# A change to a kernel

A Trainium2 kernel in raw Bass. Each change is traced through the code before it is run; then its result is given, and at the end why.

## The inputs

The reference program's inputs, by name, type and shape:

~~~text
x: float32 [8, 96, 64, 64]
L0_conv_ln1_w: float32 [96]
L0_conv_ln1_b: float32 [96]
L0_conv_in_proj_w: float32 [384, 96]
L0_conv_conv_w: float32 [192, 1, 3, 3]
L0_conv_conv_b: float32 [192]
L0_conv_x_proj_w: float32 [4, 38, 192]
L0_conv_dt_projs_w: float32 [4, 192, 6]
L0_conv_dt_projs_b: float32 [4, 192]
L0_conv_A_logs: float32 [4, 192, 16]
L0_conv_Ds: float32 [4, 192]
L0_conv_out_norm_w: float32 [192]
L0_conv_out_norm_b: float32 [192]
L0_conv_out_proj_w: float32 [96, 192]
L0_conv_skip_scale: float32 [96]
L0_conv_skip_scale2: float32 [96]
L0_conv_ln2_w: float32 [96]
L0_conv_ln2_b: float32 [96]
L0_conv_cab1_w: float32 [32, 96, 3, 3]
L0_conv_cab1_b: float32 [32]
L0_conv_cab2_w: float32 [96, 32, 3, 3]
L0_conv_cab2_b: float32 [96]
L0_conv_ca1_w: float32 [3, 96]
L0_conv_ca1_b: float32 [3]
L0_conv_ca2_w: float32 [96, 3]
L0_conv_ca2_b: float32 [96]
L1_attn_Wqkv: float32 [96, 288]
L1_attn_bqkv: float32 [288]
L1_attn_Wff: float32 [96, 96]
L1_attn_bff: float32 [96]
L1_ffn_W1: float32 [384, 96]
L1_ffn_b1: float32 [384]
L1_ffn_W2: float32 [96, 384]
L1_ffn_b2: float32 [96]
~~~

## The kernel

This version passes the check below. Parts that the changes do not touch are left out, as marked.

~~~python
from collections import namedtuple
from contextlib import ExitStack
import concourse.bass as bass
from concourse import mybir
ALU = mybir.AluOpType
ACT = mybir.ActivationFunctionType
F32 = mybir.dt.float32
BF16 = mybir.dt.bfloat16
F16 = mybir.dt.float16
FP8 = mybir.dt.float8e5
B, C, H, W = 8, 96, 64, 64
L = H * W
DI = 192
HALF = DI // 2
N = 16
R = 6
K = 4
WS = 8
XD = R + 2 * N
PT = 512
NT = L // PT
T = 1024
NC = L // T
J = 4
NS = DI * N // 128
PW = W + 2
HEADS = 6
FF = 4 * C
FT = FF // 128
EPS = 1e-5
CREDIT = 64
SEMAPHORES = """
u_made0 u_made1 u_made2 u_made3 u_stored0 u_stored1 u_stored2 u_stored3 x_loaded0 x_loaded1
x_loaded2 x_loaded3 w1_loaded centered z_silu z_stored bias1_ready w1_scaled normed squared rstd
var evacuated projected p1_zeroed log1 convolved w2_loaded pe_dt relu_made wk_loaded y_made
x_dbl_copied dbu y_stored1 y_stored0 exped reduced pe_x w2_cast scanned carried abs_made e_made
w_made ln_made delta_made du_made a_exp a_ready z_loaded0 z_loaded1 w3_loaded w3_ready acc_made
y_loaded0 y_sum13 y_loaded2 y_loaded1 y_sum02 y_loaded3 gated out_made y_normed y_centered
y_squared y_log y_var x1_made out_projected x_normed x_centered x_squared x_log x_var xl_made
cab1_done gelu_made hc_made cab2_done ca_done se_made x2_made t_normed t_centered t_squared t_log
t_var t_copied t_turned gram_added small_act small_pe small_dve t2_made attended xq_made
f_centered f_squared f_log f_var y1_made up_done h8_made o1_made down_done x_rstd y_rstd t_rstd
# ... lines 43 to 48 stand in the diff
def phase_inputs(nc, a):
    with ExitStack() as ctx:
        sb = lambda name, shape, dt=F32: ctx.enter_context(nc.sbuf_tensor(name, shape, dt))
        psum = lambda name, shape: ctx.enter_context(nc.psum_tensor(name, shape, F32))
        S = a.sems
        center, mean = sb("p1_center", [C, C]), sb("p1_mean", [C, C])
        w_in, w_in_ln = sb("p1_w_in", [C, 2 * DI]), sb("p1_w_in_ln", [C, 2 * DI])
# ... lines 56 to 63 stand in the diff
        A = sb("p1_conv", [C, 2, H, W])
# ... lines 65 to 93 stand in the diff
        @block.tensor
        def _(pe):
            pe.wait_ge(S.w1_loaded, done(NW))
            for j in range(4):
# ... lines 98 to 192 stand in the diff
            nc.vector.memset(eps[:, :], EPS).then_inc(S.p1_zeroed, 1)
# ... lines 194 to 232 stand in the diff
        psum = lambda name, shape: ctx.enter_context(nc.psum_tensor(name, shape, F32))
        S = a.sems
        BK = B * K
        a_neg, a_now = sb("a_neg", [128, K, NS]), sb("a_now", [128, NS])
        fold, eye = sb("fold", [128, 32]), sb("eye", [HALF, HALF])
        neg = sb("neg", [HALF + 1, HALF])
        w_x, w_dt, b_dt = sb("w_x", [HALF, 2, XD]), sb("w_dt", [XD, DI]), sb("b_dt", [HALF, 2])
        w_skip = sb("w_skip", [HALF, 2, HALF])
        u = sb("u", [HALF, 2, 2, T])
        xdbl = sb("xdbl", [XD, T])
        E, LG, RL = (sb(n, [HALF, T]) for n in ("E", "LG", "RL"))
        W1 = sb("W1", [HALF + 1, T])
        delta, du = LG, RL
        rep = sb("rep", [128, 2, 2, 3, T])
        BC = sb("BC", [128, 2, 2, 4, T])
        dBu = sb("dBu", [128, 4, T])
        h = sb("h", [128, 2, T])
        hC = sb("hC", [128, 6, T])
        carry = sb("carry", [128, NS])
        y = sb("y", [HALF, 2, T])
        pd = psum("pd", [128, 2, T])
        py, pp = psum("py", [128, T]), psum("pp", [128, T])
        loads = [(a_neg, a.a_log), (fold, a.fold), (eye, a.eye), (neg, a.neg)]
        NW = 16 * len(loads)
        t2 = lambda t: slice(t * PT, (t + 1) * PT)
        rep_loaded = [S.rep_loaded0, S.rep_loaded1]
        bc_loaded = [S.bc_loaded0, S.bc_loaded1, S.bc_loaded2, S.bc_loaded3]
# ... lines 260 to 265 left out
        def carries(bk, c, i):
            return (bk * (NC - 1) + c) * NS + i + 1
        def at(bk, c, i):
            return bk * NC + c + i // NS, i % NS
        block = ctx.enter_context(nc.Block())
        def chunk_loop(eng, body):
            with eng.Fori(0, BK - 1) as bk:
                for c in range(NC):
                    body(bk, c, NC)
            for c in range(NC):
                body(BK - 1, c, NC - 1 - c)
        @block.sync
        def _(sp):
            for dst, src in loads:
                sp.dma_start(dst[:], src[:]).then_inc(S.w2_loaded, 16)
            def load_weights(bk):
                sp.wait_ge(S.pe_dt, done(bk * NC * 2))
                sp.sem_inc(S.passed, 1)
                sp.wait_ge(S.relu_made, done(bk * NC * 2))
                sp.sem_inc(S.passed, 1)
                for dst, src in ((w_x, a.w_x), (w_dt, a.w_dt), (b_dt, a.b_dt)):
                    sp.dma_start(dst[:], src[bk]).then_inc(S.wk_loaded, 16)
            def load_skip(bk):
                sp.wait_ge(S.skipped, done(bk * NC * 2))
                sp.sem_inc(S.passed, 1)
                sp.dma_start(w_skip[:], a.w_skip[bk]).then_inc(S.skip_loaded, 16)
            def load_u(m, s):
                sp.wait_ge(S.skipped, done((m - 1) * 2))
                sp.sem_inc(S.passed, 1)
                sp.wait_ge(S.du_made, done((m - 1) * 2))
                sp.sem_inc(S.passed, 1)
                sp.dma_start(u[:, s, :, :], a.u_flat[m]).then_inc(u_loaded[s], 16)
            def store_bc(m, s):
                sp.wait_ge(S.x_dbl_copied, done(m + 1))
                sp.sem_inc(S.passed, 1)
                for r in range(4):
                    sp.wait_ge(bc_loaded[r], done((m - 1) * 64))
                    sp.sem_inc(S.passed, 1)
                sp.dma_start(a.bc[s], xdbl[R:XD, :]).then_inc(S.bc_stored, 16)
            def load_bc(m, s):
                sp.wait_ge(S.bc_stored, done((m + 1) * 16))
                sp.sem_inc(S.passed, 1)
                sp.wait_ge(S.dbu, done((m - 1) * NS))
                sp.sem_inc(S.passed, 1)
                sp.wait_ge(S.hc_dve, done((m - 1) * 16))
                sp.sem_inc(S.passed, 1)
                sp.wait_ge(S.hc_pool, done((m - 1) * 8))
                sp.sem_inc(S.passed, 1)
# ... lines 314 to 317 left out
            def store_prep(m, half):
                sp.wait_ge(rep_loaded[half], done(m * 64))
                sp.sem_inc(S.passed, 1)
                sp.wait_ge(S.delta_made, done(m * 2 + half + 1))
                sp.sem_inc(S.passed, 1)
                sp.dma_start(a.dd[half, 0], delta[:, :]).then_inc(S.dd_stored, 16)
                sp.wait_ge(S.du_made, done(m * 2 + half + 1))
                sp.sem_inc(S.passed, 1)
                sp.dma_start(a.dd[half, 1], du[:, :]).then_inc(S.dd_stored, 16)
            def load_rep(m, half):
                sp.wait_ge(S.dd_stored, done((m * 2 + half + 1) * 32))
                sp.sem_inc(S.passed, 1)
                sp.wait_ge(S.exped, done((m - 1) * NS + (half + 1) * NS // 2))
                sp.sem_inc(S.passed, 1)
                sp.wait_ge(S.dbu, done((m - 1) * NS + (half + 1) * NS // 2))
                sp.sem_inc(S.passed, 1)
# ... lines 334 to 336 left out
            def store_y(n, half):
                sp.wait_ge(S.y_made, done(n * 2 + half + 1))
                sp.sem_inc(S.passed, 1)
# ... lines 340 to 349 left out
            def body(bk, c, left):
                n, s = bk * NC + c, c % 2
                load_rep(n, 1)
                if left:
                    store_bc(n + 1, 1 - s)
                if c > 0:
                    store_y(n - 1, 1)
                if left:
                    load_bc(n + 1, 1 - s)
                    store_prep(n + 1, 0)
                    load_rep(n + 1, 0)
                store_y(n, 0)
                if left:
                    if left >= 2:
                        load_u(n + 2, s)
                    if c == NC - 2 and left == NC:
                        load_weights(bk + 1)
                    if c == NC - 1:
                        load_skip(bk + 1)
                    store_prep(n + 1, 1)
                if c == NC - 1:
                    store_y(n, 1)
            chunk_loop(sp, body)
            for half in range(2):
                sp.wait_ge(y_stored[half], done(16 * BK * NC))
        @block.tensor
        def _(pe):
            mm = nc.tensor.matmul
            def make_x_dbl(m, s):
                pe.wait_ge(u_loaded[s], done((m - s + 2) * 8))
                pe.wait_ge(S.wk_loaded, done((m // NC + 1) * 48))
# ... lines 381 to 397 left out
            def add_up(m, half):
                pe.wait_ge(S.relu_made, done(m * 2 + half + 1))
                pe.wait_ge(S.w_made, done(m * 2 + half + 1))
                for t in range(2):
                    mm(pp[0:HALF, t2(t)], neg[:, :], W1[:, t2(t)], start=True, stop=False)
                    mm(pp[0:HALF, t2(t)], eye[:, :], E[:, t2(t)], start=False, stop=False)
                    mm(pp[0:HALF, t2(t)], eye[:, :], RL[:, t2(t)], start=False, stop=False)
                pe.wait_ge(S.ln_made, done(m * 2 + half + 1))
                for t in range(2):
                    last = mm(pp[0:HALF, t2(t)], eye[:, :], LG[:, t2(t)], start=False, stop=True)
                last.then_inc(S.added, 1)
            def skip(n, s, half):
                if half == 0:
                    pe.wait_ge(S.skip_loaded, done((n // NC + 1) * 16))
# ... lines 412 to 433 left out
            def body(bk, c, left):
                n, s = bk * NC + c, c % 2
                for j in range(8):
                    if left and j == 0:
                        make_step(n + 1, 0)
                    if left and j == 2:
                        add_up(n + 1, 0)
                    if left and j == 6:
                        add_up(n + 1, 1)
                    if left >= 2 and j == 7:
                        make_x_dbl(n + 2, s)
                    reduce_states(n, j)
                    if j % 4 == 1:
                        skip(n, s, j // 4)
                    if left and j == 3:
                        make_step(n + 1, 1)
            chunk_loop(pe, body)
        @block.scalar
        def _(act):
            go = nc.scalar.activation
            def pick_a(bk):
                act.wait_ge(S.exped, done(bk * NC * NS))
                act.sem_inc(S.passed, 1)
                go(a_now[:, :], a_neg[:, bk % K, :], ACT.Identity).then_inc(S.a_picked, 1)
                act.wait_ge(S.a_picked, done(bk + 1))
            def expo(n, i):
# ... lines 460 to 466 left out
                go(pd[:, i % 2, :], rep[:, half, 0, g, :], ACT.Exp,
                   scale=a_now[:, i:i + 1]).then_inc(S.exped, 1)
            def save_state(bk, c, i):
                half, r, g = where(i)
                n = bk * NC + c
                if g == 2:
                    act.wait_ge(S.scanned, done(n * NS + i + 1))
                    src = h[:, i // 3 % 2, T - 1:T]
                else:
                    act.wait_ge(S.hc_dve, done((n * 8 + i // 3) * 2 + g + 1))
                    src = pd[:, i % 2, T - 1:T]
                go(carry[:, i:i + 1], src, ACT.Identity).then_inc(S.carried, 1)
                if g < 2:
                    act.wait_ge(S.carried, done(carries(bk, c, i)))
            def copy_x_dbl(m):
# ... lines 482 to 484 left out
                go(xdbl[:, :], pp[0:XD, :], ACT.Identity).then_inc(S.x_dbl_copied, 1)
            def absolute(m, half):
                act.wait_ge(S.pe_dt, done(m * 2 + half + 1))
                act.wait_ge(S.added, done(m * 2 + half))
                go(E[:, :], pp[0:HALF, :], ACT.Abs, bias=b_dt[:, half:half + 1]).then_inc(S.abs_made, 1)
            def exp_abs(m, half):
                act.wait_ge(S.abs_made, done(m * 2 + half + 1))
                go(E[:, :], E[:, :], ACT.Exp, scale=-1.0).then_inc(S.e_made, 1)
            def relu(m, half):
                act.wait_ge(S.dd_stored, done((m * 2 + half) * 32))
                go(RL[:, :], pp[0:HALF, :], ACT.Relu, bias=b_dt[:, half:half + 1]).then_inc(S.relu_made, 1)
            def one_plus(m, half):
                act.wait_ge(S.e_made, done(m * 2 + half + 1))
                go(W1[0:HALF, :], E[:, :], ACT.Identity, bias=1.0).then_inc(S.w_made, 1)
            def log(m, half):
                act.wait_ge(S.w_made, done(m * 2 + half + 1))
                act.wait_ge(S.dd_stored, done((m * 2 + half) * 32))
                go(LG[:, :], W1[0:HALF, :], ACT.Ln).then_inc(S.ln_made, 1)
            def copy_delta(m, half):
                act.wait_ge(S.added, done(m * 2 + half + 1))
                act.wait_ge(S.dd_stored, done((m * 2 + half) * 32))
                go(delta[:, :], pp[0:HALF, :], ACT.Identity).then_inc(S.delta_made, 1)
            def copy_y(n, half):
                act.wait_ge(S.reduced, done(n * 8 + half * 4 + 4))
                act.wait_ge(y_stored[half], done(n * 16))
                go(y[:, half, :], py[0:HALF, :], ACT.Identity).then_inc(S.y_made, 1)
            nc.scalar.preload_act_table_set("natural_log_exp_and_others")
            act.wait_ge(S.w2_loaded, done(NW))
            go(a_neg[:, :, :], a_neg[:, :, :], ACT.Exp).then_inc(S.a_exp, 1)
# ... lines 514 to 524 left out
            def body(bk, c, left):
                n = bk * NC + c
                for i in range(NS):
                    if c < NC - 1:
                        save_state(bk, c, i)
                    if left or i + 2 < NS:
                        if c == NC - 1 and i + 2 == NS:
                            pick_a(bk + 1)
                        expo(*at(bk, c, i + 2))
                    if i == 2 and c > 0:
                        copy_y(n - 1, 1)
                    if i == 14:
                        copy_y(n, 0)
                    if left:
                        for step, *which in AT.get(i, ()):
                            step(n + 1, *which)
                if c == NC - 1:
                    copy_y(n, 1)
            chunk_loop(act, body)
        @block.vector
        def _(dve):
            v = nc.vector
            def delta_u(m, s, half):
# ... lines 548 to 551 left out
                v.tensor_tensor(du[:, :], pp[0:HALF, :], u[:, s, half, :], ALU.mult).then_inc(S.du_made, 1)
            def scan(bk, c, i):
                half, r, g = where(i)
                n = bk * NC + c
# ... lines 556 to 559 left out
                if g == 2:
                    dve.wait_ge(S.hc_pool, done(n * 8 + i // 3 - 1))
                    if i >= 6 and c < NC - 1:
                        dve.wait_ge(S.carried, done(carries(bk, c, i - 6)))
                    dst = h[:, i // 3 % 2, :]
                else:
                    dst = pd[:, i % 2, :]
                v.tensor_tensor_scan(dst, pd[:, i % 2, :], dBu[:, i % 4, :], carry[:, i:i + 1] if c else 0.0,
                                     ALU.mult, ALU.add).then_inc(S.scanned, 1)
            def weigh(n, s, i):
# ... lines 570 to 573 left out
                v.tensor_tensor(hC[:, i % 6, :], pd[:, i % 2, :], BC[:, s, 1, r, :], ALU.mult).then_inc(S.hc_dve, 1)
            v.memset(W1[HALF:HALF + 1, :], 1.0).then_inc(S.w2_cast, 1)
            dve.wait_ge(S.a_exp, done(1))
            v.tensor_scalar(a_neg[:, :, :], a_neg[:, :, :], -1.0, None, ALU.mult).then_inc(S.a_ready, 1)
            delta_u(0, 0, 0)
            delta_u(0, 0, 1)
            def body(bk, c, left):
                n, s = bk * NC + c, c % 2
                for i in range(NS):
                    scan(bk, c, i)
                    if where(i)[2] < 2:
                        weigh(n, s, i)
                    if i == 12 and left:
                        delta_u(n + 1, 1 - s, 0)
                    if i == 23 and left:
                        delta_u(n + 1, 1 - s, 1)
            chunk_loop(dve, body)
        @block.gpsimd
        def _(pool):
            def drive(bk, c, i):
# ... lines 594 to 601 left out
                nc.gpsimd.tensor_tensor(dBu[:, i % 4, :], rep[:, half, 1, g, :], BC[:, s, 0, r, :],
                                        ALU.mult).then_inc(S.dbu, 1)
            def weigh(n, s, i):
# ... lines 605 to 607 left out
                nc.gpsimd.tensor_tensor(hC[:, i % 6, :], h[:, i // 3 % 2, :], BC[:, s, 1, r, :],
                                        ALU.mult).then_inc(S.hc_pool, 1)
            for i in range(3):
                drive(0, 0, i)
            def body(bk, c, left):
                n = bk * NC + c
                for j in range(8):
                    if not (not left and j == 7):
                        for i in range(3 * j + 3, 3 * j + 6):
                            drive(bk, c, i)
                    weigh(n, c % 2, 3 * j + 2)
            chunk_loop(pool, body)
def phase_outputs(nc, a):
    with ExitStack() as ctx:
        sb = lambda name, shape, dt=F32: ctx.enter_context(nc.sbuf_tensor("p3_" + name, shape, dt))
        S = a.sems
        center, mean = sb("center", [C, C]), sb("mean", [C, C])
# ... lines 625 to 636 left out
        eps = sb("eps", [C, 1])
# ... lines 638 to 641 left out
        ACC = sb("acc", [HALF, 2, L])
        X = sb("x", [C, L])
        XL = sb("xl", [C, PW, PW])
        G3 = sb("g3", [C, PW, W])
        hc_image = sb("hc_image", [C + 1, L])
        HC, TN = hc_image[0:C, :], hc_image
        Z = sb("z", [HALF, 2, 2, PT])
        SQ, RS, YN = sb("sq", [HALF, 2, 2 * PT]), sb("rs", [HALF, 2, PT]), sb("yn", [HALF, 2, 2, PT])
        SQ1, RS1, XN = sb("sq1", [C, 2, PT]), sb("rs1", [C, 2, PT]), sb("xn", [C, 2, PT])
# ... lines 651 to 653 left out
        XQ, Y1, H8 = sb("xq", [C, 2, PT], FP8), sb("y1", [128, FT, PT], F16), sb("h8", [128, FT, PT], FP8)
        O1 = sb("o1", [C, PT], F16)
        ps = ctx.enter_context(nc.psum_tensor("p3_ps", [128, 8, PT], F32))
        loads = [(center, a.center), (mean, a.mean), (center2, a.center2), (mean2, a.mean2), (head_mask, a.head_mask),
# ... lines 658 to 663 left out
        tile = lambda t: slice(t * PT, (t + 1) * PT)
        f_bank = (1, 7)
        z_loaded = [S.z_loaded0, S.z_loaded1]
        x_loaded, out_stored = [S.x3_loaded0, S.x3_loaded1], [S.out_stored0, S.out_stored1]
        def batch_loop(eng, body):
            with eng.Fori(0, B - 1) as b:
                body(b, True)
            body(B - 1, False)
        block = ctx.enter_context(nc.Block())
        @block.sync
        def _(sp):
            for dst, src in loads:
                sp.dma_start(dst if dst is w1_f or dst is w2_f else dst[:], src[:]).then_inc(S.w3_loaded, 16)
            sp.wait_ge(S.w3_ready, done(9))
            def load_y(b, h, k, slot, sem):
                sp.dma_start(Y[:, slot, :].rearrange("p (c t) -> p c t", c=NC),
# ... lines 680 to 689 left out
            def load_x(b, g):
                sp.wait_ge(out_stored[g], done(b * 64))
                sp.dma_start(X[:, g * 4 * PT:(g + 1) * 4 * PT], a.x[b, :, g * 4 * PT:(g + 1) * 4 * PT]) \
                  .then_inc(x_loaded[g], 16)
# ... lines 694 to 698 left out
            def body(b, more):
                if more:
                    load_y_first(b + 1, 0)
                for t in range(NT):
                    sp.wait_ge(S.gated, done(b * NT + t - 1))
                    sp.dma_start(Z[:, t % 2, :, :], a.zs[b, :, :, tile(t)]).then_inc(z_loaded[t % 2], 16)
                if more:
                    load_y_last(b + 1, 0)
                    load_y_first(b + 1, 1)
                    load_y_last(b + 1, 1)
                for g in range(2):
                    for t in range(4 * g, 4 * g + 4):
                        sp.wait_ge(S.out_made, done(b * NT + t + 1))
                        sp.dma_start(a.out[b, :, tile(t)], X[:, tile(t)]).then_inc(out_stored[g], 16)
                    if more:
                        load_x(b + 1, g)
            batch_loop(sp, body)
            for g in range(2):
                sp.wait_ge(out_stored[g], done(64 * B))
        @block.tensor
        def _(pe):
# ... lines 720 to 722 left out
            def body(b, more):
                def center_y(t):
# ... lines 725 to 727 left out
                    for out_half in range(2):
                        for in_half in range(2):
                            src = ACC[0:HALF, in_half, tile(t)].rearrange("p (w i j) -> p i w j", w=WS, i=WS)
                            last = mm(ps[0:HALF, t % 2 * 2 + out_half, :], center2[:, int(in_half != out_half), :],
                                      src, start=(in_half == 0), stop=(in_half == 1))
# ... lines 733 to 741 left out
                def project(t):
                    n = b * NT + t
                    pe.wait_ge(S.gated, done(n + 1))
                    pe.wait_ge(S.x1_made, done(n))
                    for half in range(2):
                        last = mm(ps[0:C, 5, :], w_out[:, half, :], YN[:, t % 2, half, :],
                                  start=(half == 0), stop=(half == 1))
                    last.then_inc(S.out_projected, 1)
# ... lines 750 to 755 left out
                def var_x(t):
# ... lines 757 to 759 left out
                    mm(ps[0:C, 7, :], mean[:, :], SQ1[:, t % 2, :], start=True, stop=True).then_inc(S.x_var, 1)
# ... lines 761 to 856 left out
                def var_f(t):
# ... lines 858 to 860 left out
                    mm(ps[0:C, 2, :], mean[:, :], SQ1[:, t % 2, :], start=True, stop=True).then_inc(S.f_var, 1)
                def up(t):
# ... lines 863 to 865 left out
                    pe.sem_inc(S.passed, 1)
# ... lines 867 to 869 left out
                def down(t):
# ... lines 871 to 873 left out
                    pe.sem_inc(S.passed, 1)
# ... lines 875 to 891 left out
        def _(act):
# ... lines 893 to 895 left out
            def rstd(n, bank, dst, width, log, ready):
                go(dst, ps[0:width, bank, :], ACT.Ln, bias=eps[0:width, :]).then_inc(log, 1)
                act.wait_ge(log, done(n + 1))
                go(dst, dst, ACT.Exp, scale=-0.5).then_inc(ready, 1)
            def body(b, more):
                nc.scalar.preload_act_table_set("natural_log_exp_and_others")
                for i in range(NT + 3):
                    n = b * NT + i
                    if i < NT:
                        act.wait_ge(S.y_centered, done(n + 1))
                        act.wait_ge(S.y_var, done(n - 1))
                        go(SQ[:, i % 2, :].rearrange("p (h t) -> p h t", h=2),
                           ps[0:HALF, i % 2 * 2:i % 2 * 2 + 2, :], ACT.Square).then_inc(S.y_squared, 1)
# ... lines 909 to 916 left out
                    if 2 <= i <= NT + 1:
                        act.wait_ge(S.x_centered, done(n - 1))
                        act.wait_ge(S.x_var, done(n - 3))
                        go(SQ1[:, i % 2, :], ps[0:C, 6, :], ACT.Square).then_inc(S.x_squared, 1)
                    if i >= 3:
                        act.wait_ge(S.x_normed, done(n - 2))
                        t = i - 3
                        go(XL[:, 1 + t * WS:1 + (t + 1) * WS, 1:1 + W],
                           XN[:, t % 2, :].rearrange("p (r c) -> p r c", r=WS), ACT.Identity,
                           scale=ln_w[:, :], bias=ln_b[:, :]).then_inc(S.xl_made, 1)
                for t in range(NT):
                    g, j = divmod(t, 4)
                    act.wait_ge(S.cab1_done, done(b * 2 + g + 1))
                    src = ps[32 * j:32 * j + 32, g, :].rearrange("p (r c) -> p r c", r=WS)
                    for dx in range(3):
                        lo, hi = max(0, 1 - dx), min(W, W + 1 - dx)
                        go(G3[32 * dx:32 * dx + 32, 1 + t * WS:1 + (t + 1) * WS, lo:hi],
                           src[:, :, lo + dx - 1:hi + dx - 1], ACT.Gelu,
                           bias=cab1_b[32 * j:32 * j + 32, :]).then_inc(S.gelu_made, 1)
# ... lines 936 to 940 left out
                go(hidden[:, :], ps[0:3, 4, 0:1], ACT.Relu, scale=1.0 / L, bias=ca1_b[:, :]).then_inc(S.se_made, 1)
                act.wait_ge(S.ca_done, done(b * 2 + 2))
                go(att[:, :], ps[0:C, 4, 1:2], ACT.Sigmoid, bias=ca2_b[:, :]).then_inc(S.se_made, 1)
                nc.scalar.preload_act_table_set("natural_log_exp_and_others")
                for i in range(NT + 1):
                    n = b * NT + i
                    if i < NT:
                        act.wait_ge(S.t_centered, done(n + 1))
                        act.wait_ge(S.t_var, done(n - 1))
                        go(SQ1[:, i % 2, :], ps[0:C, i % 2, :], ACT.Square).then_inc(S.t_squared, 1)
                    if i >= 1:
                        act.wait_ge(S.t_turned, done(n))
                        act.wait_ge(S.gram_added, done(n - 2))
                        go(tok[:, (i - 1) % 2, :], ps[:, 4 + (i - 1) % 2, 0:4 * (C + 1)],
                           ACT.Identity).then_inc(S.t_copied, 1)
# ... lines 956 to 960 left out
                go(gram[:, :], ps[0:C + 1, 6, 0:C + 1], ACT.Identity).then_inc(S.small_act, 1)
                act.wait_ge(S.small_pe, done(b * 4 + 1))
                go(gk[:, 0:C], ps[0:C + 1, 7, 0:C], ACT.Identity).then_inc(S.small_act, 1)
# ... lines 964 to 984 left out
        def _(dve):
# ... lines 986 to 1010 left out
            def body(b, more):
# ... lines 1012 to 1092 left out
        def _(pool):
# ... lines 1094 to 1103 left out
            def body(b, more):
                for t in range(NT):
                    n = b * NT + t
                    pool.wait_ge(S.y_scaled, done(n * 2 + 2))
                    pool.wait_ge(z_loaded[t % 2], done((b * 4 + t // 2 + 1) * 16))
                    nc.gpsimd.tensor_tensor(YN[:, t % 2], YN[:, t % 2], Z[:, t % 2], ALU.mult) \
                        .then_inc(S.gated, 1)
                if more:
                    for h in range(2):
                        add_directions(b + 1, h)
# ... lines 1114 to 1128 left out
def kernel(**inputs):
# ... lines 1130 to 1136 left out
    eye = np.eye(C, dtype=np.float32)
# ... lines 1138 to 1141 left out
    arrays = dict(
        x=f(i["x"].reshape(B, C, L)),
        center=eye - np.float32(1 / C), mean=np.full((C, C), 1 / C, np.float32),
        w_in=f(i["in_proj_w"].T), ln1_w=f(i["ln1_w"][:, None]), ln1_b=f(i["ln1_b"][:, None]),
        conv_w=f(i["conv_w"].reshape(2, HALF, 9).transpose(1, 0, 2)), conv_b=half(i["conv_b"]),
# ... lines 1147 to 1188 left out
~~~

## The check

Each version is built for the chip and then run in the instruction-level simulator with its race detector on. The run must end, and the outputs must be finite and agree with the reference within bounds. A version can fail by a data race, a semaphore race, a deadlock, NaN or inf, wrong values, a read of memory that it has not written, or a refusal by the build. The simulator fills memory that was never written with NaN and refuses most reads of bytes that still belong to an earlier tile.

## Change 1, to the kernel above

~~~diff
--- before.py
+++ after.py
@@ -43,6 +43,7 @@
 f_rstd bias_ready y_scaled xs_made o2_made y2_made passed u_loaded0 u_loaded1 skip_loaded
 bc_stored bc_loaded0 bc_loaded1 bc_loaded2 bc_loaded3 dd_stored rep_loaded0 rep_loaded1 a_picked
 skipped added hc_dve hc_pool out_stored0 out_stored1 x3_loaded0 x3_loaded1
+conv_pe x_loaded4 x_loaded5 x_loaded6 x_loaded7
 """
 def done(count):
     return count + CREDIT
@@ -56,8 +57,9 @@
         ln_w, ln_b = sb("p1_ln_w", [C, 1]), sb("p1_ln_b", [C, 1])
         proj_bias = sb("p1_proj_bias", [C, 4])
         conv_w, conv_b = sb("p1_conv_w", [C, 2, 9]), sb("p1_conv_b", [C, 2])
+        eye, diag = sb("p1_eye", [C, C]), sb("p1_diag", [C, 2, 9, C])
         eps = sb("p1_eps", [C, 1])
-        X = sb("p1_x", [C, 4, PT])
+        X = sb("p1_x", [C, NT, PT])
         SQ, RS, XN = sb("p1_sq", [C, 2, PT]), sb("p1_rs", [C, 2, PT]), sb("p1_xn", [C, 2, PT])
         P = sb("p1_image", [C, 2, PW, PW])
         Z = sb("p1_z", [C, 2, L])
@@ -65,29 +67,62 @@
         U = sb("p1_u", [C, K, L])
         pc = psum("p1_pc", [C, 2, PT])
         pv = psum("p1_pv", [C, 2, PT])
-        po = psum("p1_po", [C, 4, PT])
+        po = psum("p1_po", [C, 2, PT])
+        pz = psum("p1_pz", [C, 2, PT])
         u_made = [S.u_made0, S.u_made1, S.u_made2, S.u_made3]
         u_stored = [S.u_stored0, S.u_stored1, S.u_stored2, S.u_stored3]
-        x_loaded = [S.x_loaded0, S.x_loaded1, S.x_loaded2, S.x_loaded3]
+        x_loaded = [S.x_loaded0, S.x_loaded1, S.x_loaded2, S.x_loaded3,
+                    S.x_loaded4, S.x_loaded5, S.x_loaded6, S.x_loaded7]
         loads = [(center, a.center), (mean, a.mean), (w_in, a.w_in), (ln_w, a.ln1_w), (ln_b, a.ln1_b),
-                 (conv_w, a.conv_w), (conv_b, a.conv_b)]
+                 (conv_w, a.conv_w), (conv_b, a.conv_b), (eye, a.eye)]
         NW = 16 * len(loads)
+        STRIPS, TAPS, LAG = 4, 9, 5
+        ROWS = H // STRIPS
+        TILES = 2 * (STRIPS - 1)
+        STEPS = TILES // 2 * TAPS + LAG
+        OPS = TILES * TAPS
+        def strip(q):
+            return ROWS if q == 1 else ROWS * q - 1, H if q == STRIPS - 1 else ROWS * q + ROWS - 1
+        def strip_of(t):
+            return min((WS * t + WS) // ROWS, STRIPS - 1)
+        def convolved(m, tap):
+            s = m // 2 * TAPS + tap
+            if m % 2 == 0:
+                return s + 1 + max(s - LAG, 0)
+            return min(s + LAG, TILES // 2 * TAPS - 1) + 1 + s + 1
         block = ctx.enter_context(nc.Block())
+        def batch_loop(eng, body):
+            body(0, True, True)
+            with eng.Fori(1, B - 1) as b:
+                body(b, False, True)
+            body(B - 1, False, False)
         @block.sync
         def _(sp):
             for dst, src in loads:
                 sp.dma_start(dst[:], src[:]).then_inc(S.w1_loaded, 16)
-            with sp.Fori(0, B) as b:
+            def load_x(b):
                 for t in range(NT):
-                    sp.wait_ge(S.centered, done(b * NT + t + 1 - 4))
-                    sp.dma_start(X[:, t % 4, :], a.x[b, :, t * PT:(t + 1) * PT]).then_inc(x_loaded[t % 4], 16)
+                    sp.wait_ge(S.centered, done((b - 1) * NT + t + 1))
+                    sp.sem_inc(S.passed, 1)
+                    sp.dma_start(X[:, t, :], a.x[b, :, t * PT:(t + 1) * PT]).then_inc(x_loaded[t], 16)
+            def store_u(b, h):
+                for k in (0, 1, 2, 3):
+                    sp.wait_ge(u_made[k], done((b * 2 + h + 1) * (NT if k < 2 else 1)))
+                    sp.sem_inc(S.passed, 1)
+                    sp.dma_start(a.u[b, k, :, :, h, :].rearrange("c p t -> p c t"),
+                                 U[:, k, :].rearrange("p (c t) -> p c t", c=NC)).then_inc(u_stored[k], 16)
+            def body(b, first, more):
+                if more:
+                    load_x(b + 1)
+                if not first:
+                    store_u(b - 1, 1)
                 sp.wait_ge(S.z_silu, done(b + 1))
+                sp.sem_inc(S.passed, 1)
                 sp.dma_start(a.zs[b], Z[:, :, :]).then_inc(S.z_stored, 16)
-                for h in range(2):
-                    for k in (0, 2, 1, 3):
-                        sp.wait_ge(u_made[k], done((b * 2 + h + 1) * (NT if k < 2 else 1)))
-                        sp.dma_start(a.u[b, k, :, :, h, :].rearrange("c p t -> p c t"),
-                                     U[:, k, :].rearrange("p (c t) -> p c t", c=NC)).then_inc(u_stored[k], 16)
+                store_u(b, 0)
+            load_x(0)
+            batch_loop(sp, body)
+            store_u(B - 1, 1)
             sp.wait_ge(S.z_stored, done(16 * B))
             for k in range(K):
                 sp.wait_ge(u_stored[k], done(16 * B * 2))
@@ -98,95 +133,142 @@
                 last = nc.tensor.matmul(po[:, 0, j:j + 1], w_in[:, j * C:(j + 1) * C], ln_b[:, :],
                                         start=True, stop=True)
             last.then_inc(S.bias1_ready, 1)
-            pe.wait_ge(S.w1_scaled, done(2))
-            with pe.Fori(0, B) as b:
-                def centre(t):
-                    n = b * NT + t
-                    pe.wait_ge(x_loaded[t % 4], done((b * 2 + t // 4 + 1) * 16))
-                    pe.wait_ge(S.normed, done(n - 1))
-                    nc.tensor.matmul(pc[:, t % 2, :], center[:, :], X[:, t % 4, :],
-                                     start=True, stop=True).then_inc(S.centered, 1)
-                def variance(t):
-                    n = b * NT + t
-                    pe.wait_ge(S.squared, done(n + 1))
-                    pe.wait_ge(S.rstd, done(n - 1))
-                    nc.tensor.matmul(pv[:, t % 2, :], mean[:, :], SQ[:, t % 2, :],
-                                     start=True, stop=True).then_inc(S.var, 1)
-                def project(t):
-                    n = b * NT + t
-                    pe.wait_ge(S.normed, done(n + 1))
-                    for j in range(4):
-                        pe.wait_ge(S.evacuated, done((n - 1) * 4 + j + 1))
-                        nc.tensor.matmul(po[:, j, :], w_in_ln[:, j * C:(j + 1) * C], XN[:, t % 2, :],
-                                         start=True, stop=True).then_inc(S.projected, 1)
-                centre(0)
+            pe.wait_ge(S.w1_scaled, done(20))
+            def centre(b, t):
+                n = b * NT + t
+                pe.wait_ge(x_loaded[t], done((b + 1) * 16))
+                pe.wait_ge(S.normed, done(n - 1))
+                nc.tensor.matmul(pc[:, t % 2, :], center[:, :], X[:, t, :],
+                                 start=True, stop=True).then_inc(S.centered, 1)
+            def variance(b, t):
+                n = b * NT + t
+                pe.wait_ge(S.squared, done(n + 1))
+                pe.wait_ge(S.rstd, done(n - 1))
+                nc.tensor.matmul(pv[:, t % 2, :], mean[:, :], SQ[:, t % 2, :],
+                                 start=True, stop=True).then_inc(S.var, 1)
+            def project(b, t):
+                n = b * NT + t
+                pe.wait_ge(S.normed, done(n + 1))
+                for j in range(4):
+                    pe.wait_ge(S.evacuated, done(n * 4 + j - 1))
+                    nc.tensor.matmul(po[:, j % 2, :], w_in_ln[:, j * C:(j + 1) * C], XN[:, t % 2, :],
+                                     start=True, stop=True).then_inc(S.projected, 1)
+            def convolve(b, h):
+                pe.wait_ge(S.evacuated, done((b * NT + 2) * 4 + h + 1))
+                for k in range(2):
+                    pe.wait_ge(u_made[k], done((b * 2 + h - 1) * NT + 2))
+                for tap in range(TAPS):
+                    for t in range(2):
+                        top = t * WS + tap // 3
+                        op = nc.tensor.matmul(pz[:, t, :], diag[:, h, tap, :],
+                                              P[:, h, top:top + WS, tap % 3:tap % 3 + W],
+                                              start=(tap == 0), stop=(tap == TAPS - 1))
+                        if tap == TAPS - 1:
+                            op.then_inc(S.conv_pe, 1)
+            def norm(b, with_convolution):
+                centre(b, 0)
                 for t in range(NT):
                     if t + 1 < NT:
-                        centre(t + 1)
-                    variance(t)
+                        centre(b, t + 1)
+                    if t == 0 and with_convolution:
+                        convolve(b - 1, 1)
+                    variance(b, t)
                     if t > 0:
-                        project(t - 1)
-                project(NT - 1)
+                        project(b, t - 1)
+                project(b, NT - 1)
+            def body(b, first, more):
+                convolve(b, 0)
+                if more:
+                    norm(b + 1, True)
+                else:
+                    convolve(b, 1)
+            norm(0, False)
+            batch_loop(pe, body)
         @block.scalar
         def _(act):
             act.wait_ge(S.bias1_ready, done(1))
             nc.scalar.copy(proj_bias[:, :], po[:, 0, 0:4]).then_inc(S.w1_scaled, 1)
-            act.wait_ge(S.w1_scaled, done(2))
+            act.wait_ge(S.w1_scaled, done(20))
             act.wait_ge(S.p1_zeroed, done(2))
-            with act.Fori(0, B) as b:
+            def square(b, t):
+                n = b * NT + t
+                act.wait_ge(S.centered, done(n + 1))
+                act.wait_ge(S.var, done(n - 1))
+                nc.scalar.activation(SQ[:, t % 2, :], pc[:, t % 2, :], ACT.Square).then_inc(S.squared, 1)
+            def rstd(b, t):
+                n = b * NT + t
+                act.wait_ge(S.var, done(n + 1))
+                act.wait_ge(S.normed, done(n - 1))
+                nc.scalar.activation(RS[:, t % 2, :], pv[:, t % 2, :], ACT.Ln,
+                                     bias=eps[:, :]).then_inc(S.log1, 1)
+                act.wait_ge(S.log1, done(n + 1))
+                nc.scalar.activation(RS[:, t % 2, :], RS[:, t % 2, :], ACT.Exp,
+                                     scale=-0.5).then_inc(S.rstd, 1)
+            def evacuate(b, t):
+                n = b * NT + t
+                for j in range(4):
+                    if j == 1:
+                        q = strip_of(t) if t > 0 else 0
+                        if q == 0:
+                            act.wait_ge(S.conv_pe, done(b * 4))
+                        else:
+                            act.wait_ge(S.convolved, done((b - 1) * OPS + convolved(2 + q, TAPS - 1)))
+                    act.wait_ge(S.projected, done(n * 4 + j + 1))
+                    if j < 2:
+                        dst = P[:, j, 1 + t * WS:1 + (t + 1) * WS, 1:1 + W]
+                        src = po[:, j % 2, :].rearrange("p (r c) -> p r c", r=WS)
+                    else:
+                        dst, src = Z[:, j - 2, t * PT:(t + 1) * PT], po[:, j % 2, :]
+                    nc.scalar.activation(dst, src, ACT.Identity,
+                                         bias=proj_bias[:, j:j + 1]).then_inc(S.evacuated, 1)
+            def norm(b):
                 nc.scalar.preload_act_table_set("natural_log_exp_and_others")
-                def square(t):
-                    n = b * NT + t
-                    act.wait_ge(S.centered, done(n + 1))
-                    act.wait_ge(S.var, done(n - 1))
-                    nc.scalar.activation(SQ[:, t % 2, :], pc[:, t % 2, :], ACT.Square).then_inc(S.squared, 1)
-                def rstd(t):
-                    n = b * NT + t
-                    act.wait_ge(S.var, done(n + 1))
-                    act.wait_ge(S.normed, done(n - 1))
-                    nc.scalar.activation(RS[:, t % 2, :], pv[:, t % 2, :], ACT.Ln,
-                                         bias=eps[:, :]).then_inc(S.log1, 1)
-                    act.wait_ge(S.log1, done(n + 1))
-                    nc.scalar.activation(RS[:, t % 2, :], RS[:, t % 2, :], ACT.Exp,
-                                         scale=-0.5).then_inc(S.rstd, 1)
-                def evacuate(t):
-                    n = b * NT + t
-                    for j in range(4):
-                        act.wait_ge(S.projected, done(n * 4 + j + 1))
-                        if j < 2:
-                            dst = P[:, j, 1 + t * WS:1 + (t + 1) * WS, 1:1 + W]
-                            src = po[:, j, :].rearrange("p (r c) -> p r c", r=WS)
-                        else:
-                            dst, src = Z[:, j - 2, t * PT:(t + 1) * PT], po[:, j, :]
-                        nc.scalar.activation(dst, src, ACT.Identity,
-                                             bias=proj_bias[:, j:j + 1]).then_inc(S.evacuated, 1)
-                square(0)
+                act.wait_ge(S.z_stored, done(b * 16))
+                square(b, 0)
                 for t in range(NT):
                     if t + 1 < NT:
-                        square(t + 1)
-                    rstd(t)
-                    if t == 1:
-                        act.wait_ge(S.convolved, done(b * NT * 18))
-                        act.wait_ge(S.z_stored, done(b * 16))
+                        square(b, t + 1)
+                    rstd(b, t)
                     if t > 0:
-                        evacuate(t - 1)
-                evacuate(NT - 1)
+                        evacuate(b, t - 1)
+                evacuate(b, NT - 1)
+            def silu_z(b):
                 act.wait_ge(S.evacuated, done((b + 1) * NT * 4))
                 nc.scalar.activation(Z[:, :, :], Z[:, :, :], ACT.Silu).then_inc(S.z_silu, 1)
-                for h in range(2):
-                    act.wait_ge(S.convolved, done((b + 1) * NT * 18 - 1 + h))
-                    for k in range(2):
-                        act.wait_ge(u_stored[k], done((b * 2 + h) * 16))
-                        act.wait_ge(u_made[k + 2], done(b * 2 + h))
-                        for t in range(NT):
-                            rows = A[:, h, t * WS:(t + 1) * WS, :]
-                            if k == 0:
-                                dst = U[:, 0, t * PT:(t + 1) * PT].rearrange("p (w i j) -> p i w j", w=WS, i=WS)
-                                src = rows.rearrange("p i (w j) -> p i w j", j=WS)
-                            else:
-                                dst = U[:, 1, :].rearrange("p (w g j i) -> p g w j i", w=WS, g=WS, j=WS)[:, t]
-                                src = rows.rearrange("p i (w j) -> p w j i", j=WS)
-                            nc.scalar.activation(dst, src, ACT.Silu, bias=conv_b[:, h:h + 1]).then_inc(u_made[k], 1)
+            def silu_u(b, h, k, t):
+                if t == 0:
+                    act.wait_ge(u_stored[k], done((b * 2 + h) * 16))
+                    act.wait_ge(u_made[k + 2], done(b * 2 + h))
+                if t < 2:
+                    act.wait_ge(S.conv_pe, done((b * 2 + h) * 2 + t + 1))
+                    rows = pz[:, t, :].rearrange("p (i w) -> p i w", i=WS)
+                else:
+                    act.wait_ge(S.convolved, done(b * OPS + convolved(3 * h + strip_of(t) - 1, TAPS - 1)))
+                    rows = A[:, h, t * WS:(t + 1) * WS, :]
+                if k == 0:
+                    dst = U[:, 0, t * PT:(t + 1) * PT].rearrange("p (w i j) -> p i w j", w=WS, i=WS)
+                    src = rows.rearrange("p i (w j) -> p i w j", j=WS)
+                else:
+                    dst = U[:, 1, :].rearrange("p (w g j i) -> p g w j i", w=WS, g=WS, j=WS)[:, t]
+                    src = rows.rearrange("p i (w j) -> p w j i", j=WS)
+                nc.scalar.activation(dst, src, ACT.Silu, bias=conv_b[:, h:h + 1]).then_inc(u_made[k], 1)
+            def silu_half(b, h):
+                for k in range(2):
+                    for t in range(2):
+                        silu_u(b, h, k, t)
+                for k in range(2):
+                    for t in range(2, NT):
+                        silu_u(b, h, k, t)
+            def body(b, first, more):
+                silu_half(b, 0)
+                if more:
+                    norm(b + 1)
+                silu_half(b, 1)
+                if more:
+                    silu_z(b + 1)
+            norm(0)
+            silu_z(0)
+            batch_loop(act, body)
         @block.vector
         def _(dve):
             nc.vector.memset(P[:, :, :, :], 0.0).then_inc(S.p1_zeroed, 1)
@@ -194,39 +276,53 @@
             dve.wait_ge(S.w1_loaded, done(NW))
             nc.vector.tensor_scalar(w_in_ln[:, :], w_in[:, :], ln_w[:, 0:1], None,
                                     ALU.mult).then_inc(S.w1_scaled, 1)
-            with dve.Fori(0, B) as b:
-                def normalise(t):
-                    n = b * NT + t
-                    dve.wait_ge(S.rstd, done(n + 1))
-                    dve.wait_ge(S.projected, done((n - 1) * 4))
-                    nc.vector.tensor_tensor(XN[:, t % 2, :], pc[:, t % 2, :], RS[:, t % 2, :],
-                                            ALU.mult).then_inc(S.normed, 1)
-                def convolve(t):
-                    top, end = max(WS * t - 1, 0), H if t == NT - 1 else WS * t + WS - 1
-                    dve.wait_ge(S.evacuated, done((b * NT + t + 1) * 4))
-                    if t == 0:
-                        dve.wait_ge(S.u_made0, done(b * 2 * NT))
-                        dve.wait_ge(S.u_made1, done(b * 2 * NT))
-                    for tap in range(9):
-                        for h in range(2):
-                            src = P[:, h, top + tap // 3:end + tap // 3, tap % 3:tap % 3 + W]
-                            if tap == 0:
-                                op = nc.vector.tensor_scalar(A[:, h, top:end], src, conv_w[:, h, 0:1], None, ALU.mult)
-                            else:
-                                dve.wait_ge(S.convolved, done((b * NT + t) * 18 + tap * 2 + h - 1))
-                                op = nc.vector.scalar_tensor_tensor(A[:, h, top:end], src, conv_w[:, h, tap:tap + 1],
-                                                                    A[:, h, top:end], ALU.mult, ALU.add)
-                            op.then_inc(S.convolved, 1)
-                for t in range(NT):
-                    normalise(t)
-                    if t > 0:
-                        convolve(t - 1)
-                convolve(NT - 1)
-                for h in range(2):
+            for h in range(2):
+                for tap in range(TAPS):
+                    nc.vector.tensor_scalar(diag[:, h, tap, :], eye[:, :], conv_w[:, h, tap:tap + 1], None,
+                                            ALU.mult).then_inc(S.w1_scaled, 1)
+            def normalise(b, t):
+                n = b * NT + t
+                dve.wait_ge(S.rstd, done(n + 1))
+                dve.wait_ge(S.projected, done((n - 1) * 4))
+                nc.vector.tensor_tensor(XN[:, t % 2, :], pc[:, t % 2, :], RS[:, t % 2, :],
+                                        ALU.mult).then_inc(S.normed, 1)
+            def convolve(b, m, tap):
+                h, q = m // 3, m % 3 + 1
+                top, end = strip(q)
+                src = P[:, h, top + tap // 3:end + tap // 3, tap % 3:tap % 3 + W]
+                if tap == 0:
+                    dve.wait_ge(S.evacuated, done((b * NT + 2 * q + 1) * 4 + h + 1))
                     for k in range(2):
-                        dve.wait_ge(u_made[k], done((b * 2 + h + 1) * NT))
-                        dve.wait_ge(u_stored[k + 2], done((b * 2 + h) * 16))
-                        nc.vector.tensor_copy(U[:, k + 2, :], U[:, k, ::-1]).then_inc(u_made[k + 2], 1)
+                        dve.wait_ge(u_made[k], done((b * 2 + h - 2) * NT + 2 * q + 2))
+                    op = nc.vector.tensor_scalar(A[:, h, top:end], src, conv_w[:, h, 0:1], None, ALU.mult)
+                else:
+                    dve.wait_ge(S.convolved, done(b * OPS + convolved(m, tap - 1)))
+                    op = nc.vector.scalar_tensor_tensor(A[:, h, top:end], src, conv_w[:, h, tap:tap + 1],
+                                                        A[:, h, top:end], ALU.mult, ALU.add)
+                op.then_inc(S.convolved, 1)
+            def reverse(b, h, k):
+                dve.wait_ge(u_made[k], done((b * 2 + h + 1) * NT))
+                dve.wait_ge(u_stored[k + 2], done((b * 2 + h) * 16))
+                nc.vector.tensor_copy(U[:, k + 2, :], U[:, k, ::-1]).then_inc(u_made[k + 2], 1)
+            def body(b, first, more):
+                for s in range(STEPS):
+                    if s < STEPS - LAG:
+                        convolve(b, s // TAPS * 2, s % TAPS)
+                    if s >= LAG:
+                        convolve(b, (s - LAG) // TAPS * 2 + 1, (s - LAG) % TAPS)
+                    if s in (1, 3, 5, 7):
+                        normalise(b, 4 + s // 2)
+                    if s in (11, 13) and not first:
+                        reverse(b - 1, 1, (s - 11) // 2)
+                    if s in (21, 23):
+                        reverse(b, 0, (s - 21) // 2)
+                    if s in (24, 26, 28, 30) and more:
+                        normalise(b + 1, (s - 24) // 2)
+            for t in range(4):
+                normalise(0, t)
+            batch_loop(dve, body)
+            for k in range(2):
+                reverse(B - 1, 1, k)
 def phase_scan(nc, a):
     with ExitStack() as ctx:
         sb = lambda name, shape, dt=F32: ctx.enter_context(nc.sbuf_tensor(name, shape, dt))
~~~

### Trace

**Step 1. The hunks in order.**
- Semaphore list: adds `conv_pe` and `x_loaded4..7`.
- Buffers: adds `eye` and `diag`. `X` grows to 8 tiles, `po` shrinks to 2 banks, and `pz` takes 2 banks.
- Helpers: `strip`, `strip_of`, `convolved` and `batch_loop`.
- SP: `load_x` runs a batch ahead, and `store_u(b-1, 1)` moves into the next batch.
- PE: `po` alternates on `j % 2`. `convolve` does rows 0..15 into `pz`. `norm(b+1)` runs inside body b.
- ACT: new waits before the `P` writes, `silu_half` reads `pz` or `A`, and `norm(b+1)` sits between the halves.
- DVE: 18 `diag` ops, two interleaved convolution streams, and `normalise` and `reverse` placed by step.

**Step 2. Space.** Bytes per partition:
- center, mean, w_in and w_in_ln: 3840
- eye 384, diag 6912, X 16384
- SQ, RS and XN: 12288
- P 34848, Z 32768, A 32768, U 65536
- small tensors: 108

The total is 205836, against about 212992 usable, so 7156 remain. PSUM is 2+2+2+2 = 8 banks, exactly full. `[C, 2, PT]` in fp32 gives one 2 KiB bank per slot, so no group straddles two banks.

**Step 3. Start-up.** `w1_scaled` receives 1 (ACT copy) + 1 (`w_in_ln`) + 18 (`diag`) = 20, which both waits ask for. `eye` is in `loads`, so `NW` covers it before DVE reads it. `eye` and `a.eye` are 96 by 96. Each `diag[:, h, tap, :]` is diagonal, so using it as lhsT multiplies channel p by `conv_w[p]`. The bias matmul's use of `po` bank 0 is read before 20 is reached.

**Step 4. Is the counting function `convolved` right?** `TILES` = 6, `STEPS` = 27+5 = 32, `OPS` = 54. In step s the even op comes first. Before it lie s even ops and max(s-5, 0) odd ones, giving `s + 1 + max(s - LAG, 0)`. For an odd strip with index s, issued in step s+5, min(s+5, 26)+1 evens and s+1 odds are out. m=5, tap 8 gives 27+27 = 54, matching the total. m=3 ends at 41, m=4 at 48.

**Step 5. Do the strips cover the image with the right inputs?** Strips are 16..30, 31..46 and 47..63, and PE does 0..15. Strip 1 reads padded rows 16..32, image rows 15..31, last in tile 3; its wait is 3·4+h+1. Strip 2 needs image row 47 (tile 5), and strip 3 needs tile 7; the waits give `2q+1` = 5 and 7. PE reads up to image row 16, tile 2, matching `(b * NT + 2) * 4 + h + 1`. Padding is zeroed before `evacuated` can move, through ACT's `p1_zeroed` wait.

**Step 6. Reads of `A`.** `strip_of(t)` for t=2..7 is 1,2,2,3,3,3. Tile 3 (rows 24..31) needs strips 1 and 2. m=0 ends at step 8 and m=1 at 13; for h=1, m=3 ends at step 22 and m=4 at 26. Tile 5 waits for strip 3, which ends after strip 2 in both halves. Overwriting `A` waits `u_made[k]` at `(b*2+h-2)*NT + 2q+2`: tiles through 3, 5 and 7 of the previous batch's same half, both k.

**Step 7. Can ACT overwrite `P` while it is still read?** For j=0 there is no printed wait. `norm(b+1)` follows `silu_half(b, 0)`, whose waits include `conv_pe` for both tiles and m=2's last tap, so all readers of `P[:, 0]` are past. For j=1, tile 0 waits `conv_pe` at 4b, all of PE's previous batch. Tiles 1 and 2 wait m=3, tiles 3 and 4 m=4, tiles 5..7 m=5. Strip 1 touches tiles 1..3, strip 2 tiles 3..5, strip 3 tiles 5..7. Each last reader is named.

**Step 8. PSUM slots.** `po`: projection (n, j) reuses the bank of two projections earlier, index 4n+j-2, and waits 4n+j-1. That is exact across a tile edge too. `pz`: half number 2b+h waits `u_made[k]` at `(b*2+h-1)*NT + 2` for both k, hence after ACT's four reads. The two interleaved tap groups lie in different banks, so one `start=True` cannot clear the other's bits. The Trainium skill's PSUM page makes that clearing per bank and quadrant. `conv_pe` rides on the last tap of each tile; the TensorE page says matmuls complete in program order.

**Step 9. DMA slots.** `load_x(b+1)` waits `centered` at `b*NT + t + 1` before reusing `X[:, t]`, and that centre had waited the earlier load; each `x_loaded[t]` therefore has one DMA in flight. `U[k]` is rewritten after `u_stored[k]` at (2b+h)·16 and after the reverse, through `u_made[k + 2]`. `Z` is rewritten after the new `z_stored` wait at the head of `norm`. `batch_loop` covers 0, 1..6, 7, and the last `store_u(B - 1, 1)` makes 16 stores per k.

**Step 10. Does batch 0 stall?** DVE issues normalise 0..3, then m=0 asks `evacuated` 13. ACT's tile 3 evacuation follows `square(5)`; `centre(5)` needs `normed` 4, which is available. m=1 at step 5 asks 21: `centre(7)` needs 6, supplied by normalise 5 at step 3. m=2 at step 9 asks 29, after normalise 7 at step 7.

**Step 11. A middle batch, b.** ACT's `silu_half(b, 0)` waits `store_u(b-1, 1)` and `reverse(b-1, 1)`. DVE reaches the latter at steps 11 and 13, needing `silu_half(b-1, 1)`, earlier on ACT. SP's `load_x(b+1)` needs only batch b's centres, fed by steps 1..7. `norm(b+1)` needs `z_stored` for b, which SP issues after those reverses.

Normalise 0 of b+1 at step 24 needs variance, behind PE's `convolve(b, 1)`, which needs ACT's already issued half 0. Normalise 3 at step 30 needs projection of tile 1, thus tile 1's j=1 evacuation, waiting m=3 (step 22). m=4 and m=5 are required only by tiles 3 and 5, whose evacuations are needed by DVE in the next body. No cycle appears.

**Step 12. The last batch.** PE does `convolve(7, 0)` then `convolve(7, 1)`. The latter waits ACT's first `pz` reads, which depend on the former only. `store_u(7, 0)` needs the reverses of steps 21 and 23, and then ACT may write half 1. DVE's closing reverses follow `silu_half(7, 1)`; all end.

**Step 13. Legality.** The tap operand is `[96, 8, 64]`, 512 moving columns into one bank. Phase three already gives matmul a multi-dimensional rhs with a flat output. ACT reads `pz` in fp32 with strides, which is permitted. DVE's paired SBUF operands all start at partition 0.

**Step 14. Weighing.** No fault was reached. The riskiest new access is ACT's `P[:, 1]` write for the next batch while DVE still convolves half 1. It is closed by `act.wait_ge(S.convolved, done((b - 1) * OPS + convolved(2 + q, TAPS - 1)))` together with the tile 0 `conv_pe` wait. What remains is unseen builder behaviour. The forecast is a pass.

Verdict before the run: it passes the check (chance of passing: 87 in 100).

### Result

The version passed the check. It also gave the right result on a Trainium2 chip.

## Why change 1 passed

A near version failed with a semaphore race:

~~~text
SemaphoreRace: Activation (I-1151) waits for semaphore $117 w1_scaled >= 66, which can be met by DVE (I-1976) (incremented it to 65), DVE (I-1977) (incremented it to 66) and also by DVE (I-1976) (incremented it to 65), DVE (I-1977) (incremented it to 66), DVE (I-1978) (incremented it to 67), DVE (I-1979) (incremented it to 68), DVE (I-1980) (incremented it to 69), DVE (I-1981) (incremented it to 70), DVE (I-1982) (incremented it to 71), DVE (I-1983) (incremented it to 72), DVE (I-1984) (incremented it to 73), DVE (I-1985) (incremented it to 74), DVE (I-1986) (incremented it to 76), DVE (I-1987) (incremented it to 77), DVE (I-1988) (incremented it to 78): on hardware the wait may pass after e [cut]
~~~

From that version to this one:

~~~diff
--- before.py
+++ after.py
@@ -44,5 +44,5 @@
 bc_stored bc_loaded0 bc_loaded1 bc_loaded2 bc_loaded3 dd_stored rep_loaded0 rep_loaded1 a_picked
 skipped added hc_dve hc_pool out_stored0 out_stored1 x3_loaded0 x3_loaded1
-conv_pe
+conv_pe x_loaded4 x_loaded5 x_loaded6 x_loaded7
 """
 def done(count):
@@ -72,5 +72,6 @@
         u_made = [S.u_made0, S.u_made1, S.u_made2, S.u_made3]
         u_stored = [S.u_stored0, S.u_stored1, S.u_stored2, S.u_stored3]
-        x_loaded = [S.x_loaded0, S.x_loaded1, S.x_loaded2, S.x_loaded3]
+        x_loaded = [S.x_loaded0, S.x_loaded1, S.x_loaded2, S.x_loaded3,
+                    S.x_loaded4, S.x_loaded5, S.x_loaded6, S.x_loaded7]
         loads = [(center, a.center), (mean, a.mean), (w_in, a.w_in), (ln_w, a.ln1_w), (ln_b, a.ln1_b),
                  (conv_w, a.conv_w), (conv_b, a.conv_b), (eye, a.eye)]
@@ -104,5 +105,5 @@
                     sp.wait_ge(S.centered, done((b - 1) * NT + t + 1))
                     sp.sem_inc(S.passed, 1)
-                    sp.dma_start(X[:, t, :], a.x[b, :, t * PT:(t + 1) * PT]).then_inc(x_loaded[t % 4], 16)
+                    sp.dma_start(X[:, t, :], a.x[b, :, t * PT:(t + 1) * PT]).then_inc(x_loaded[t], 16)
             def store_u(b, h):
                 for k in (0, 1, 2, 3):
@@ -136,5 +137,5 @@
             def centre(b, t):
                 n = b * NT + t
-                pe.wait_ge(x_loaded[t % 4], done((b * 2 + t // 4 + 1) * 16))
+                pe.wait_ge(x_loaded[t], done((b + 1) * 16))
                 pe.wait_ge(S.normed, done(n - 1))
                 nc.tensor.matmul(pc[:, t % 2, :], center[:, :], X[:, t, :],
@@ -188,5 +189,5 @@
             act.wait_ge(S.bias1_ready, done(1))
             nc.scalar.copy(proj_bias[:, :], po[:, 0, 0:4]).then_inc(S.w1_scaled, 1)
-            act.wait_ge(S.w1_scaled, done(2))
+            act.wait_ge(S.w1_scaled, done(20))
             act.wait_ge(S.p1_zeroed, done(2))
             def square(b, t):
~~~

`w1_scaled` has producers on two engines: one increment from ACT's `nc.scalar.copy(proj_bias[:, :], po[:, 0, 0:4])`, and from DVE one for `w_in_ln` plus 2·9 = 18 for `diag`, 20 in all. ACT's `act.wait_ge(S.w1_scaled, done(20))` asks for 84, credit included. Only the full set reaches that, so no subset can stand in for the copy whose `proj_bias` `evacuate` reads later.

The near version kept `done(2)`, right when the copy and `w_in_ln` were the only increments. Its message shows ACT waiting for 66 and DVE alone bringing the semaphore to 65 and 66. The listed values jump from 74 to 76; the missing 75 is likely ACT's copy, which the message does not name. The wait could thus pass on DVE's work with the copy unfinished. That several sets of increments can meet one wait is the message's rule; the total comes from the code.

The widest new overlap, DVE still convolving half 1 while ACT fills `P[:, 1]` for the next batch, is held by the `S.convolved` wait before j=1 and by `conv_pe` at tile 0. No run shows those removed (not run). The chip result was reported separately from the simulator pass.

The trace in hindsight. The forecast was right. Step 3 gave the count: 1+1+18 = 20, "which both waits ask for", though it did not say what a smaller count would admit. Step 11 is false in "m=4 and m=5 are required only by tiles 3 and 5": the j=1 evacuations of tiles 3, 4 and 5 to 7 wait for them, and so do the `A` reads of `silu_half(b, 1)`. Step 12 is false in "depend on the former only": ACT's first `pz` reads of batch 7 also wait for `u_stored[k]` at 14·16 = 224 and `u_made[k + 2]` at 14, before credit. Both are met by batch 6's half 1, so neither makes a cycle. The result settles the doubt about builder behaviour for this version.

To carry over. When a change adds increments to a semaphore that several engines raise, recount every wait on it and check whether the new increments together with the old ones can reach the old threshold before another engine's producer has finished.
